# A change to a kernel

A Trainium2 kernel in raw Bass. Each change is traced through the code before it is run; then its result is given, and at the end why.

## The inputs

The reference program's inputs, by name, type and shape:

~~~text
L0_attn_x: float32 [1, 4096, 256]
L0_attn_w_in: float32 [512, 256]
L0_attn_b_in: float32 [512]
L0_attn_A: float32 [256, 64]
L0_attn_Bm: float32 [256, 64]
L0_attn_Cm: float32 [256, 64]
L0_attn_Dv: float32 [256]
L0_attn_w_out: float32 [256, 256]
L0_attn_b_out: float32 [256]
L0_attn_g_norm: float32 [256]
L0_ffn_wg: float32 [256, 8]
L0_ffn_w1: float32 [8, 256, 1024]
L0_ffn_b1: float32 [8, 1024]
L0_ffn_w2: float32 [8, 1024, 256]
L0_ffn_b2: float32 [8, 256]
L1_attn_Wq_down: float32 [256, 1024]
L1_attn_Wk_down: float32 [256, 1024]
L1_attn_Wv_down: float32 [256, 1024]
L1_attn_Wq_up_c: float32 [64, 8]
L1_attn_Wq_up_e: float32 [64, 8]
L1_attn_Wk_up_c: float32 [64, 8]
L1_attn_Wk_up_e: float32 [64, 8]
L1_attn_Wv_up: float32 [64, 16]
L1_attn_Wc: float32 [256, 256]
L1_ffn_input_ids: int32 [2, 128]
L1_ffn_gate_w: float32 [16, 256]
L1_ffn_gate_b: float32 [16]
L1_ffn_w13: float32 [16, 256, 256]
L1_ffn_w2: float32 [16, 256, 128]
L1_ffn_w13_s: float32 [256, 256]
L1_ffn_w2_s: float32 [256, 128]
~~~

## The kernel

This version passes the check below. Parts that the changes do not touch are left out, as marked.

~~~python
from contextlib import ExitStack
import concourse.bass as bass
from concourse import mybir
P = 128
ACT = mybir.ActivationFunctionType
ALU = mybir.AluOpType
AX = mybir.AxisListType
F32 = mybir.dt.float32
BF16 = mybir.dt.bfloat16
U32 = mybir.dt.uint32
F32R = mybir.dt.float32r
T = 4096
D = 256
DH = D // P
TS = 2
TP = T // TS
NS = 64
# ... lines 18 to 29 stand in the diff
CAP = K_MOE * ((T + E_MOE - 1) // E_MOE)
SLOTS = E_MOE * CAP
RMS_EPS = 1e-6
LN_EPS = 1e-5
HIGH, LOW = 0, 1
SPLIT = ((HIGH, HIGH), (LOW, HIGH), (HIGH, LOW))
class Parts:
    pass
class Steps:
    def __init__(self, sem, base=0):
        self.sem, self.base, self.n = sem, base, 0
    def link(self, eng, ins):
        self.n += 1
        ins.then_inc(self.sem, 1)
        eng.wait_ge(self.sem, self.base + self.n)
def project_in(nc, k, a):
    with ExitStack() as ctx:
        sb, sem = k.sbuf(ctx), k.stage_sem
        xT = sb("xsT", [P, DH, TP])
        sq = sb("xsq", [P, 2, DH, CH])
        rms = sb("rms", [P, 2, CH])
        sig = sb("gate_sig", [P, 2, CH])
# ... lines 52 to 69 stand in the diff
                sp.dma_start(xT[:, :, c * CH:(c + 1) * CH],
                             a["xs_T"].rearrange("(h p) t -> p h t", p=P)[:, :, c * CH:(c + 1) * CH]).then_inc(x_in[c], 16)
                if c == 0:
                    sp.dma_start(g[:, :], a["g_norm"].rearrange("(h p) -> p h", p=P),
                                 allow_slow_non_contiguous=True).then_inc(gb_in, 16)
# ... lines 75 to 109 stand in the diff
                dve.wait_ge(x_in[c], 16)
                if c >= 2:
                    dve.wait_ge(meansq, c - 1)
                dve.tensor_tensor(sq[:, c % 2, :, :], xT[:, :, cols], xT[:, :, cols], ALU.mult).then_inc(squares, 1)
            for c in range(NC):
                cols = slice(c * CH, (c + 1) * CH)
                dve.wait_ge(root, c + 1)
                dve.reciprocal(rms[:, c % 2, :], rms[:, c % 2, :]).then_inc(inv_ready, 1)
                dve.wait_ge(inv_ready, c + 1)
# ... lines 119 to 135 stand in the diff
            pe.wait_ge(const_ready, 5)
            for c in range(NC):
                pe.wait_ge(squares, c + 1)
                for h in range(DH):
# ... lines 140 to 334 stand in the diff
        block = loc.enter_context(nc.Block())
        @block.sync
        def _(sp):
            sp.dma_start(k.xpT[:, :, WARM:WARM + TP], a["x_proj"].rearrange("(h p) t -> p h t", p=P)).then_inc(back, 16)
            sp.wait_ge(back, 16)
def scan_steps(nc, k, a):
    U = 8
    with ExitStack() as ctx:
        sb, sem = k.sbuf(ctx), k.stage_sem
        h = sb("seq_h", [P, 2, DH, NS])
        ha = sb("seq_ha", [P, 2, DH, NS])
        u = sb("seq_u", [P, 2, DH, NS])
        junk = sb("seq_junk", [P, NS])
        xs = sb("seq_x", [P, DH, U])
        ys = sb("seq_y", [P, DH, U])
        zeroed, x_slab, ha_ready, u_ready, h_ready, y_ready, y_saved = (sem("seq_" + n) for n in (
            "zeroed", "x_slab", "ha_ready", "u_ready", "h_ready", "y_ready", "y_saved"))
        block = ctx.enter_context(nc.Block())
# ... lines 353 to 385 left out
        def _(act):
            with act.Fori(0, TP // U) as i:
                for t in range(U):
                    act.wait_ge(u_ready, i * U + t + 1)
                    act.activation(h[:, t % 2, :, :], u[:, t % 2, :, :], ACT.Tanh).then_inc(h_ready, 1)
# ... lines 391 to 395 left out
LNG = 4
class Norm:
# ... lines 398 to 402 left out
        added, aggregated, _, _, _ = k.ln_sems
# ... lines 404 to 409 left out
    def root(self, act, g):
        k = self.k
        _, aggregated, root, _, _ = k.ln_sems
        act.wait_ge(aggregated, NT // LNG * self.turn + g + 1)
        act.activation(k.rstd[:, g * LNG:(g + 1) * LNG], k.moments[:, g * LNG:(g + 1) * LNG, 1], ACT.Sqrt,
                       bias=k.eps[:, 1:2]).then_inc(root, 1)
    def apply(self, dve, g):
        k = self.k
        _, _, root, inv, normed = k.ln_sems
        dve.wait_ge(root, NT // LNG * self.turn + g + 1)
        dve.reciprocal(k.rstd[:, g * LNG:(g + 1) * LNG], k.rstd[:, g * LNG:(g + 1) * LNG]).then_inc(inv, 1)
        dve.wait_ge(inv, NT // LNG * self.turn + g + 1)
        for n in range(g * LNG, (g + 1) * LNG):
            last = dve.tensor_scalar(k.stream[:, n, :], k.stream[:, n, :], k.moments[:, n, 0:1], k.rstd[:, n:n + 1],
                                     ALU.subtract, ALU.mult)
        last.then_inc(normed, 1)
    def wait(self, eng, g):
        eng.wait_ge(self.k.ln_sems[4], NT // LNG * self.turn + g + 1)
NG_LN = NT // LNG
def project_out(nc, k, a, fold):
    norm = Norm(k)
    assert CH == LNG * P
    with ExitStack() as ctx:
        sb, sem = k.sbuf(ctx), k.stage_sem
        w = sb("w_out_sb", [P, DH, D])
        bo = sb("b_out_sb", [P, D])
        wg = sb("wg_sb", [P, DH, E_MOE])
# ... lines 437 to 466 stand in the diff
        def _(dve):
            NC = TP // CH
            for c in range(NC):
                cols = slice(c * CH, (c + 1) * CH)
                for h in range(DH):
                    dve.tensor_tensor(k.gateT[:, h, cols], k.xpT[:, h, WARM + c * CH:WARM + (c + 1) * CH],
                                      k.gateT[:, h, cols], ALU.mult).then_inc(z_ready, 1)
            for i in range(NPAIR):
                if i * 2 % LNG == 0:
                    dve.wait_ge(biased, i * 2 // LNG + 1)
                dve.wait_ge(projected, i + 1)
                pair = k.stream[:, 2 * i:2 * i + 2, :]
                dve.tensor_tensor(pair, pair, ps[:, i % 4, 0:D].unsqueeze(1).to_broadcast([P, 2, D]), ALU.add).then_inc(added, 1)
# ... lines 480 to 550 left out
        block = loc.enter_context(nc.Block())
        @block.gpsimd
        def _(pool):
            pool.iota(iota_i[:, :], pattern=[[1, 16]], base=0, channel_multiplier=0).then_inc(made, 1)
            pool.memset(k.before[:, :], 1.0).then_inc(tri, 1)
            pool.wait_ge(tri, 1)
            pool.affine_select(out=k.before[:, :], in_=k.before[:, :], compare_op=ALU.is_ge, fill=0.0,
                               base=-1, pattern=[[1, P]], channel_multiplier=-1).then_inc(tri, 1)
        @block.vector
        def _(dve):
            dve.wait_ge(made, 1)
            dve.tensor_copy(k.iota[:, :], iota_i[:, :]).then_inc(made, 1)
def route_tokens(nc, k, a, fold):
    with ExitStack() as ctx:
        sb, sem = k.sbuf(ctx), k.stage_sem
# ... lines 566 to 574 left out
        slot = sb("route_slot", [P, K_MOE, NT])
# ... lines 576 to 579 left out
        ps = k.psum
        block = ctx.enter_context(nc.Block())
        @block.sync
        def _(sp):
            fold["store"](sp)
        @block.gpsimd
        def _(pool):
            fold["lows"](pool)
        @block.tensor
        def _(pe):
            fold["tensor"](pe)
            pe.wait_ge(step, 4)
            pe.matmul(ps[:, 6, 0:2 * P], k.before[:, :], pairs[:, :, :, :], start=True, stop=True)
            pe.matmul(ps[:, 5, 0:2 * P], k.ones[:, :], pairs[:, :, :, :], start=True, stop=True).then_inc(prefixed, 1)
        @block.scalar
        def _(act):
            fold["scalar"](act)
            act.wait_ge(gap, 1)
            act.activation(k.gate[:, 1, :], k.gate[:, 0, :], ACT.Exp).then_inc(es, 1)
# ... lines 599 to 653 left out
def experts(nc, k, a):
    ST = CAP // P
    HT = HID // P
    G = CH // P
# ... lines 658 to 661 left out
        sb, sem = k.sbuf(ctx), k.stage_sem
# ... lines 663 to 671 left out
        b1 = sb("b1_sb", [P, E_MOE, HT])
        b2 = sb("b2_sb", [P, E_MOE, D])
        b1e = sb("b1_now", [P, HT])
        b_in, b1_ready, x_in, w1_in, w2_in, w1_high, w1_low, w2_high, w2_low = (sem("moe_" + n) for n in (
            "biases", "b1_ready", "x_in", "w1_in", "w2_in", "w1_high", "w1_low", "w2_high", "w2_low"))
        turned, x_high, x_low, hidden, relued, hid_high, hid_low, summed, saved, y_out, y_free = (sem("moe_" + n) for n in (
            "turned", "x_high", "x_low", "hidden", "relued", "hid_high", "hid_low", "summed", "saved", "y_out", "y_free"))
        ps = k.psum
        block = ctx.enter_context(nc.Block())
# ... lines 681 to 690 left out
            def load_x(e):
                sp.dma_start(xe[:, :, :], a["inbox"][bass.ds(e * CAP, CAP), :].rearrange("(s p) d -> p s d", p=P)).then_inc(x_in, 16)
# ... lines 693 to 830 left out
LAT = 64
NCH = T // CH
QT = CH // P
# ... lines 834 to 838 left out
    sb, sem = k.sbuf(ctx), k.sem
# ... lines 840 to 845 left out
    zeroed, down_in, up_in, folded, copied, turned, high, low = (sem("fold_" + n) for n in (
        "zeroed", "down_in", "up_in", "folded", "copied", "turned", "high", "low"))
    def load(sp):
        for w, src in enumerate((a["wq_down_T"], a["wk_down_T"], a["wv_down_T"])):
# ... lines 850 to 899 left out
def combine_and_project(nc, k, a):
    R = 12
    XR = 3
    NU = NCH * 2
    TURN, QKV = 2, 5
    PLAIN, ROT = 0, 1
    norm = Norm(k)
    with ExitStack() as ctx:
        sb, sem = k.sbuf(ctx), k.stage_sem
        xT = sb("x2_T", [P, 2, DH, XR * CH], F32R)
# ... lines 910 to 914 left out
        parts = sb("qk_split", [P, 2, 2, 2, CH], F32R)
        fetched = [sem(f"fetched{r}") for r in range(R)]
        first, added, turned, x_high, x_low = (sem("combine_" + n) for n in ("first", "added", "turned", "high", "low"))
# ... lines 918 to 920 left out
        projected, high, low = ([sem(f"qkv_{n}{r}") for r in (PLAIN, ROT)] for n in ("projected", "high", "low"))
        v_ones = sem("qkv_v_ones")
        stored = [[sem(f"qkv_stored{r}{b}") for b in (0, 1)] for r in (PLAIN, ROT)]
        ps = k.psum
        def columns(part, i):
            at = i % (2 * XR) * 2 * P
            return xT[:, part, :, at:at + 2 * P].rearrange("c h (p j) -> c h j p", j=2)
        def turn_bank(h):
            return ps[:, 7, h * 2 * P:(h + 1) * 2 * P].rearrange("c (j p) -> c j p", j=2)
        def bank(m, r, rot=0):
# ... lines 931 to 935 left out
        block = ctx.enter_context(nc.Block())
# ... lines 937 to 988 left out
            def project(out, weights, column, w, cols):
                for n, (wp, xp) in enumerate(SPLIT):
                    for h in range(DH):
                        last = pe.matmul(out, weights[:, wp, w, h, column:column + P], xT[:, xp, h, cols],
                                         start=(n == 0 and h == 0), stop=(n == 2 and h == DH - 1))
                return last
# ... lines 995 to 1077 left out
            def add(n, c):
                if c == 0:
                    dve.wait_ge(fetched[n % R], 32 * (n // R + 1))
                else:
                    dve.wait_ge(first, n + 1)
                dve.scalar_tensor_tensor(k.stream[:, n, :], got[:, n % R, c, :], k.gate[:, c, n:n + 1], k.stream[:, n, :],
                                         ALU.mult, ALU.add).then_inc(added if c else first, 1)
# ... lines 1085 to 1129 left out
MIDDLE = ((0, 7), (1, 6), (2, 5), (3, 4))
RISING = ((0, 1), (2, 3), (4, 5), (6, 7))
NPH = NH // 2
NSEG = NPH * len(MIDDLE)
SEGMENTS = RISING + (NPH - 2) * MIDDLE + RISING[::-1]
# ... lines 1135 to 1138 left out
S_BANKS = WIDE_S * RING_S
RING_ST = 7 - S_BANKS
# ... lines 1141 to 1145 left out
    rows = [(n, x, i, m) for n in range(NSEG) for x, qc in enumerate(SEGMENTS[n])
            for i in range(QT * qc, QT * qc + QT) for m in range(qc + 1)]
# ... lines 1148 to 1157 left out
    units, rows = attention_units()
# ... lines 1159 to 1163 left out
    pe, half, act, dve = 0, [0, 0], 0, 0
# ... lines 1165 to 1171 left out
        half[j] = begin + 30 + 0.42 * columns + (110 if diag else 0)
# ... lines 1173 to 1232 left out
        start, _, kind, x = min((c for c in can if c[0] <= soonest + SOON), key=lambda c: c[1])
# ... lines 1234 to 1268 left out
    units, rows = attention_units()
    plan_pe, plan_act, plan_dve, _ = attention_plan()
# ... lines 1271 to 1288 left out
        sb, sem = k.sbuf(ctx), k.stage_sem
# ... lines 1290 to 1303 left out
        consts, cleared, ones_in = (sem("at_" + n) for n in ("consts", "cleared", "ones_in"))
# ... lines 1305 to 1311 left out
        ps = k.psum
        block = ctx.enter_context(nc.Block())
# ... lines 1314 to 1551 left out
        sb, sem = k.sbuf(ctx), k.stage_sem
        wc = sb("wc_sb", [P, DH, D])
        loaded, projected, added = (sem("pa_" + n) for n in ("loaded", "projected", "added"))
        x_turned, high, low = (sem("x3_" + n) for n in ("turned", "high", "low"))
        ps = k.psum
        block = ctx.enter_context(nc.Block())
        @block.sync
        def _(sp):
            sp.dma_start(wc[:, :, :], a["wc"].rearrange("(h p) e -> p h e", p=P)).then_inc(loaded, 16)
# ... lines 1561 to 1585 left out
        def _(act):
            def turn(g):
                for i in range(g * PAIRS_LN, (g + 1) * PAIRS_LN):
                    act.wait_ge(x_turned, i + 1)
                    act.activation(xT[:, HIGH, :, i * 2 * P:(i + 1) * 2 * P],
                                   ps[:, 2 + i % 2, :].rearrange("c (h t) -> c h t", h=DH), ACT.Copy).then_inc(high, 1)
            for n in range(NT):
                if n % LNG == 2 and n // LNG >= 1:
                    norm.root(act, n // LNG - 1)
                if n % LNG == 3 and n // LNG >= 2:
                    turn(n // LNG - 2)
            norm.root(act, NG_LN - 1)
            turn(NG_LN - 2)
            turn(NG_LN - 1)
# ... lines 1600 to 1628 left out
        sb, sem = k.sbuf(ctx), k.stage_sem
# ... lines 1630 to 1642 left out
        loaded, logits, scored, step = (sem("we_" + n) for n in ("loaded", "logits", "scored", "step"))
        ps = k.psum
        block = ctx.enter_context(nc.Block())
        @block.sync
        def _(sp):
            sp.dma_start(wg[:, :, :], a["gate_w_T"].rearrange("(h p) e -> p h e", p=P)).then_inc(loaded, 16)
            sp.dma_start(gb[:, :], a["gate_b"].partition_broadcast(P)).then_inc(loaded, 16)
# ... lines 1650 to 1665 left out
        def _(act):
            act.wait_ge(loaded, 32)
            act.activation(wg_part[:, HIGH, :, :], wg[:, :, :], ACT.Copy).then_inc(w_split, 1)
            for c in range(NCH):
                act.wait_ge(l_chunk, c + 1)
                act.activation(logits_T[:, c * CH:(c + 1) * CH], ps[0:NE, c % 4, :], ACT.Copy).then_inc(l_copied, 1)
            act.wait_ge(logits, 1)
            act.activation(scores[:, :, :], ps[:, 4, :].rearrange("p (n e) -> p n e", e=NE), ACT.Sigmoid).then_inc(scored, 1)
# ... lines 1674 to 1700 left out
def swiglu_experts(nc, k, a, xT, out):
# ... lines 1702 to 1704 left out
    with ExitStack() as ctx:
        sb, sem = k.sbuf(ctx), k.stage_sem
        w_raw = k.attnT[:, 0, 0:WCOLS + D]
        w_part = sb("w_part", [P, 2, 2, WCOLS + D], F32R)
        sig = sb("sig", [P, 2, CH])
# ... lines 1710 to 1712 left out
        w_in, w_high, w_low, stored = (sem("sw_" + n) for n in ("w_in", "w_high", "w_low", "stored"))
        up_done, sig_done, t_done, full, high, low, down_done, added = (sem("sw_" + n) for n in (
            "up", "sig", "t", "full", "high", "low", "down", "added"))
        ps = k.psum
        block = ctx.enter_context(nc.Block())
# ... lines 1718 to 1772 left out
        def _(act):
# ... lines 1774 to 1777 left out
            def sigmoid(e, b, c):
# ... lines 1779 to 1787 left out
            def first():
# ... lines 1789 to 1803 left out
        def _(pool):
            def weights(e, b):
                pool.wait_ge(w_high, e + 1)
                pool.tensor_tensor(w_part[:, b, LOW, :], w_raw[:, :], w_part[:, b, HIGH, :].bitcast(F32), ALU.subtract).then_inc(w_low, 1)
            pool.sem_inc(w_low, 1)
            weights(0, 0)
            with pool.Fori(0, NE // 2) as i:
                weights(2 * i + 1, 1)
                weights(2 * i + 2, 0)
        @block.vector
        def _(dve):
# ... lines 1815 to 1828 left out
            def first():
# ... lines 1830 to 1850 left out
def build_program(nc, a, out):
    with ExitStack() as ctx:
        k = Parts()
        k.passing = []
        def stage_sem(name):
            k.passing.append(nc.alloc_semaphore(name=name))
            return k.passing[-1]
        k.stage_sem = stage_sem
        k.sem = lambda name: nc.alloc_semaphore(name=name)
        k.sbuf = lambda c: (lambda name, shape, dt=F32: c.enter_context(nc.sbuf_tensor(name, shape, dt)))
        sb = k.sbuf(ctx)
        k.psum = ctx.enter_context(nc.psum_tensor("psum", [P, 8, CH], F32))
        k.stream = sb("stream", [P, NT, D])
        k.ident = sb("ident", [P, P])
        k.ones = sb("ones", [P, P])
        k.zeros = sb("zeros", [P, D])
        k.eps = sb("eps", [P, 2])
        k.stats = sb("stats", [P, NT, 6])
        k.moments = sb("moments", [P, NT, 2])
        k.rstd = sb("rstd", [P, NT])
# ... lines 1871 to 1877 stand in the diff
        k.gate = sb("gate", [P, K_MOE, NT])
# ... lines 1879 to 1886 left out
def build_attention(nc, k, a, out):
    with ExitStack() as ctx:
        sb = k.sbuf(ctx)
# ... lines 1890 to 1894 left out
        with ExitStack() as inner:
            si = k.sbuf(inner)
# ... lines 1897 to 1901 left out
        xT = sb("x3_T", [P, 2, DH, T], F32R)
        project_attention(nc, k, a, xT)
        free_semaphores(nc, k)
        k.comb = sb("comb", [P, NEX, NT])
        weigh_experts(nc, k, a, xT)
        swiglu_experts(nc, k, a, xT, out)
def build_scan(nc, k, a):
    with ExitStack() as scan:
        ss = k.sbuf(scan)
        k.xpT, k.gateT = ss("xpT", [P, DH, XW]), ss("gateT", [P, DH, TP])
# ... lines 1912 to 1919 stand in the diff
            reload_x(nc, k, a)
# ... lines 1921 to 1924 left out
        with ExitStack() as routing:
            a["fold_parts"] = nc.dram_tensor("fold_parts", [P, 2 * 3 * DH * D], F32).ap()
            a["rot_parts"] = nc.dram_tensor("rot_parts", [P, 2 * 2 * DH * P], F32).ap()
# ... lines 1928 to 1966 left out
    for name, (shape, dt) in SCRATCH.items():
# ... lines 1968 to 1972 left out
~~~

## The check

Each version is built for the chip and then run in the instruction-level simulator with its race detector on. The run must end, and the outputs must be finite and agree with the reference within bounds. A version can fail by a data race, a semaphore race, a deadlock, NaN or inf, wrong values, a read of memory that it has not written, or a refusal by the build. The simulator fills memory that was never written with NaN and refuses most reads of bytes that still belong to an earlier tile.

## Change 1, to the kernel above

~~~diff
--- before.py
+++ after.py
@@ -18,12 +18,16 @@
 NT = T // P
 NPAIR = TP // P
 CH = 512
-CHUNKS = 8
+CHUNKS = 16
 LEN = TP // CHUNKS
 WARM = 20
-BL = 12
-RING_X = 4
-XW = WARM + TP + LEN - BL + 2 * BL
+XW = WARM + TP + LEN
+BX = 4
+BY = 16
+JR, RR = 16, 8
+SEGMENTS = ((0, 8), (8, 32), (32, (WARM + LEN) // BX))
+SEG_ORDER = (0, 2, 1)
+HELD = 32
 E_MOE = 8
 K_MOE = 2
 HID = 1024
@@ -52,18 +56,33 @@
         w = sb("w_in_sb", [P, DH, 2 * D])
         g = sb("g_norm_sb", [P, DH])
         b = sb("b_in_sb", [P, 2 * DH])
-        w_in, gb_in = sem("w_in_in"), sem("gb_in")
+        cm = sb("cm_sb", [P, DH, NS])
+        bexp = sb("b_spread_out", [P, 2, 2, DH, DH, NS], F32R)
+        w_in, gb_in, bm_in, ab_in = sem("w_in_in"), sem("gb_in"), sem("bm_in"), sem("ab_in")
         x_in = [sem(f"xsT_in{c}") for c in range(TP // CH)]
         const_ready, squares, meansq, root, scaled = (sem(n) for n in (
             "ones_ready", "squares_ready", "meansq_ready", "root_ready", "scaled_ready"))
         inv_ready, projected, drained, sigmoid, gated = (sem(n) for n in (
             "inv_rms_ready", "xz_ready", "xz_drained", "gate_sigmoid", "gate_done"))
-        cm = sb("cm_sb", [P, DH, NS])
-        ab_in, csum, copied, a_copied = (sem(n) for n in ("ab_in", "csum_ready", "csum_copied", "a_copied"))
-        diag = k.stream[:, :, :].rearrange("p n c -> p (n c)").rearrange("p (s q) -> p s q", s=NS)
+        cleared, b_zero, b_high, b_low, b_saved = (sem(n) for n in (
+            "x_rows_cleared", "b_rows_zero", "b_high", "b_low", "b_rows_saved"))
+        summed, copied, y_zero, x_high, x_low = (sem(n) for n in (
+            "csum_ready", "csum_copied", "y_weights_zero", "x_high", "x_low"))
         NC = TP // CH
+        NX = DH * NC
         ps = k.psum
         block = ctx.enter_context(nc.Block())
+        held = k.stream[:, :, :].rearrange("p n c -> p (n c)").rearrange("p (b q h e) -> p b q h e", q=2, h=DH, e=BX * CHUNKS)
+        late = sq[:, :, :, :].rearrange("p i h c -> p (i h c)").rearrange("p (b q h e) -> p b q h e", q=2, h=DH, e=BX * CHUNKS)
+        def x_parts(i):
+            b0, b1 = SEGMENTS[i]
+            return held[:, b0:b1] if b1 <= HELD else late[:, 0:b1 - b0]
+        def x_part(i, part, h):
+            return x_parts(i)[:, :, part, h, :].rearrange("p b (t c) -> p b t c", c=CHUNKS)
+        def x_steps(i, h):
+            b0, b1 = SEGMENTS[i]
+            over = k.xpT[:, h, b0 * BX:b0 * BX + TP].rearrange("p (c l) -> p c l", l=LEN)[:, :, 0:(b1 - b0) * BX]
+            return over.rearrange("p c (b t) -> p b t c", t=BX)
         @block.sync
         def _(sp):
             for c in range(NC):
@@ -75,35 +94,47 @@
                     sp.dma_start(b[:, :], a["b_in"].rearrange("(e p) -> p e", p=P),
                                  allow_slow_non_contiguous=True).then_inc(gb_in, 16)
                     sp.dma_start(w[:, :, :], a["w_in_T"].rearrange("(h p) e -> p h e", p=P)).then_inc(w_in, 16)
-            for dst, src in ((k.A, a["A"]), (k.B, a["Bm"]), (cm, a["Cm"])):
+                    sp.dma_start(k.B[:, :, :], a["Bm"].rearrange("(h p) s -> p h s", p=P)).then_inc(bm_in, 16)
+            for dst, src in ((k.A, a["A"]), (cm, a["Cm"])):
                 sp.dma_start(dst[:, :, :], src.rearrange("(h p) s -> p h s", p=P)).then_inc(ab_in, 16)
             sp.dma_start(k.Dv[:, :], a["Dv"].rearrange("(h p) -> p h", p=P), allow_slow_non_contiguous=True).then_inc(ab_in, 16)
-            sp.wait_ge(k.zeros_ready, 1)
-            for e in range(8):
-                sp.dma_start(a["inbox"][e * 1024:(e + 1) * 1024, :].rearrange("(s p) c -> p s c", p=P),
-                             k.zeros[:, :].unsqueeze(1).to_broadcast([P, 8, D])).then_inc(k.inbox_zeroed, 16)
-            sp.wait_ge(drained, DH * NC)
+            sp.wait_ge(b_low, DH)
+            sp.dma_start(a["b_rows"], bexp[:, :, :, :, :, :].rearrange("p u q h g s -> p (u q h g s)").bitcast(F32)).then_inc(b_saved, 16)
+            sp.wait_ge(b_saved, 16)
+            for j in range(JR):
+                sp.dma_start(k.Bw[RR * j:RR * j + RR, :, :].bitcast(F32),
+                             a["b_rows"].rearrange("(m j) (r e) -> j r m e", j=JR, r=RR)[j]).then_inc(k.b_in, 16)
+            sp.wait_ge(x_low, DH)
+            for u in range(2):
+                save_x(sp, k, a, 0, u, x_parts(0))
+            sp.wait_ge(cleared, 2)
+            sp.wait_ge(k.rows_saved[0], 32)
+            for blk in range(2):
+                load_x_rows(sp, k, a, blk)
+            for n, i in enumerate(SEG_ORDER[1:]):
+                sp.wait_ge(x_low, DH * (n + 2))
+                for u in range(2):
+                    save_x(sp, k, a, i, u, x_parts(i))
             sp.dma_start(a["x_proj"].rearrange("(h p) t -> p h t", p=P), k.xpT[:, :, WARM:WARM + TP]).then_inc(k.x_saved, 16)
-            sp.wait_ge(ab_in, 64)
+            sp.wait_ge(ab_in, 48)
+            sp.wait_ge(k.rows_saved[len(SEGMENTS) - 1], 32)
         @block.gpsimd
         def _(pool):
             pool.memset(k.ident[:, :], 0.0).then_inc(const_ready, 1)
             pool.memset(k.ones[:, :], 1.0).then_inc(const_ready, 1)
             pool.memset(k.eps[:, 0:1], RMS_EPS).then_inc(const_ready, 1)
             pool.memset(k.eps[:, 1:2], LN_EPS).then_inc(const_ready, 1)
-            pool.memset(k.zeros[:, :], 0.0).then_inc(k.zeros_ready, 1)
             pool.wait_ge(const_ready, 4)
             pool.affine_select(out=k.ident[:, :], in_=k.ident[:, :], compare_op=ALU.not_equal, fill=1.0,
                                base=0, pattern=[[-1, P]], channel_multiplier=1).then_inc(const_ready, 1)
-            pool.wait_ge(const_ready, 5)
-            pool.wait_ge(copied, 1)
-            for s in range(0, NS, 16):
-                pool.tensor_tensor(diag[:, s:s + 16, :], k.ident[:, :].unsqueeze(1).to_broadcast([P, 16, P]),
-                                   k.csum[:, 0, s:s + 16].unsqueeze(2).to_broadcast([P, 16, P]), ALU.mult).then_inc(k.diags, 1)
+            pool.memset(bexp[:, :, :, :, :, :].bitcast(F32), 0.0).then_inc(b_zero, 1)
+            for i in range(2):
+                pool.memset(k.X[:, i, :, :, :].bitcast(F32), 0.0).then_inc(cleared, 1)
+            pool.memset(k.Wy[:, :, :], 0.0).then_inc(y_zero, 1)
+            pool.memset(k.zeros[:, :], 0.0).then_inc(k.zeros_ready, 1)
         @block.vector
         def _(dve):
-            dve.memset(k.xpT[:, :, 0:WARM], 0.0)
-            dve.memset(k.xpT[:, :, WARM + TP:], 0.0)
+            dve.memset(k.xpT[:, :, 0:WARM], 0.0).then_inc(drained, 1)
             dve.wait_ge(gb_in, 32)
             for c in range(NC):
                 cols = slice(c * CH, (c + 1) * CH)
@@ -119,17 +150,31 @@
                 for h in range(DH):
                     dve.scalar_tensor_tensor(xT[:, h, cols], xT[:, h, cols], g[:, h:h + 1], rms[:, c % 2, :],
                                              ALU.mult, ALU.mult).then_inc(scaled, 1)
-                if c == NC - 1:
-                    dve.wait_ge(csum, 1)
-                    dve.tensor_copy(k.csum[:, 0, :], ps[:, 1, 0:NS]).then_inc(copied, 1)
-                    dve.tensor_copy(k.csum[:, 1, :], ps[:, 1, 0:NS]).then_inc(copied, 1)
-                    dve.tensor_copy(ps[:, 0, 0:DH * NS].rearrange("p (h s) -> p h s", h=DH), k.A[:, :, :]).then_inc(a_copied, 1)
+                if c == 1:
+                    dve.wait_ge(b_high, DH)
+                    for h in range(DH):
+                        dve.tensor_tensor(bexp[:, LOW, :, h, h, :], k.B[:, h, :].unsqueeze(1).to_broadcast([P, 2, NS]),
+                                          bexp[:, HIGH, :, h, h, :].bitcast(F32), ALU.subtract).then_inc(b_low, 1)
+            dve.wait_ge(meansq, NC)
+            for n, i in enumerate(SEG_ORDER):
+                for h in range(DH):
+                    dve.wait_ge(x_high, DH * n + h + 1)
+                    dve.tensor_tensor(x_part(i, LOW, h).bitcast(F32R), x_steps(i, h), x_part(i, HIGH, h), ALU.subtract).then_inc(x_low, 1)
+            dve.wait_ge(summed, 1)
+            dve.tensor_copy(k.A2[:, :], ps[:, 0, 0:P]).then_inc(copied, 1)
+            dve.tensor_copy(k.csum[:, 0, :], ps[:, 2, 0:NS]).then_inc(copied, 1)
+            dve.tensor_copy(k.csum[:, 1, :], ps[:, 2, 0:NS]).then_inc(copied, 1)
+            dve.wait_ge(y_zero, 1)
+            for h in range(DH):
+                rows = slice(h * NS, (h + 1) * NS)
+                spots = k.Wy[rows, :, :].rearrange("p t m -> p (t m)")[:, h:h + (BY - 1) * (2 * BY + DH) + 1:2 * BY + DH]
+                dve.tensor_copy(spots, ps[rows, 1, 0:1].to_broadcast([NS, BY])).then_inc(copied, 1)
             for c in range(NC):
                 cols = slice(c * CH, (c + 1) * CH)
                 for h in range(DH):
                     n = c * DH + h
                     dve.wait_ge(sigmoid, n + 1)
-                    dve.scalar_tensor_tensor(k.gateT[:, h, cols], ps[:, 4 + n % 2, :], b[:, DH + h:DH + h + 1],
+                    dve.scalar_tensor_tensor(k.gateT[:, h, cols], ps[:, 4 + n % 4, :], b[:, DH + h:DH + h + 1],
                                              sig[:, n % 2, :], ALU.add, ALU.mult).then_inc(gated, 1)
         @block.tensor
         def _(pe):
@@ -140,195 +185,224 @@
                     last = pe.matmul(ps[:, c, :], k.ones[:, :], sq[:, c % 2, h, :], start=(h == 0), stop=(h == DH - 1))
                 last.then_inc(meansq, 1)
             pe.wait_ge(w_in, 16)
+            def project(e, c, bank):
+                for h in range(DH):
+                    last = pe.matmul(ps[:, bank, :], w[:, h, e * P:(e + 1) * P], xT[:, h, c * CH:(c + 1) * CH],
+                                     start=(h == 0), stop=(h == DH - 1))
+                last.then_inc(projected, 1)
             for c in range(NC):
-                if c == 1:
-                    pe.wait_ge(ab_in, 64)
-                    pe.wait_ge(root, NC)
-                    for h in range(DH):
-                        last = pe.matmul(ps[:, 1, 0:NS], k.ones[:, :], cm[:, h, :], start=(h == 0), stop=(h == DH - 1))
-                    last.then_inc(csum, 1)
-                cols = slice(c * CH, (c + 1) * CH)
                 pe.wait_ge(scaled, DH * (c + 1))
-                for e in range(2 * DH):
-                    bank = 6 + e if e < DH else 4 + (e - DH)
-                    if c >= 1:
-                        if e < DH:
-                            pe.wait_ge(drained, DH * (c - 1) + e + 1)
-                        else:
-                            pe.wait_ge(gated, DH * (c - 1) + e - DH + 1)
-                    for h in range(DH):
-                        last = pe.matmul(ps[:, bank, :], w[:, h, e * P:(e + 1) * P], xT[:, h, cols],
-                                         start=(h == 0), stop=(h == DH - 1))
-                    last.then_inc(projected, 1)
+                for e in range(DH):
+                    n = c * DH + e
+                    if n >= 4:
+                        pe.wait_ge(drained, 1 + n - 3)
+                    project(e, c, 4 + n % 4)
+            pe.wait_ge(ab_in, 48)
+            pe.wait_ge(root, NC)
+            pe.transpose(ps[:, 0, 0:P], k.A[:, :, :].rearrange("p h s -> p (h s)"), k.ident[:, :])
+            for h in range(DH):
+                pe.matmul(ps[:, 2, 0:NS], k.ones[:, :], cm[:, h, :], start=(h == 0), stop=(h == DH - 1))
+            for rows in (slice(0, NS), slice(NS, P)):
+                for h in range(DH):
+                    last = pe.matmul(ps[rows, 1, 0:1], cm[:, h, :], k.ones[:, 0:1], start=(h == 0), stop=(h == DH - 1))
+            last.then_inc(summed, 1)
+            for c in range(NC):
+                for e in range(DH):
+                    n = c * DH + e
+                    if n < 4:
+                        pe.wait_ge(drained, 1 + NX - 4 + n + 1)
+                    else:
+                        pe.wait_ge(gated, n - 3)
+                    project(DH + e, c, 4 + n % 4)
         @block.scalar
         def _(act):
             act.wait_ge(const_ready, 5)
             for c in range(NC):
                 act.wait_ge(meansq, c + 1)
+                if c == 2:
+                    act.wait_ge(bm_in, 16)
+                    act.wait_ge(b_zero, 1)
+                    for h in range(DH):
+                        act.activation(bexp[:, HIGH, :, h, h, :], k.B[:, h, :].unsqueeze(1).to_broadcast([P, 2, NS]), ACT.Copy).then_inc(b_high, 1)
                 if c >= 2:
                     act.wait_ge(scaled, DH * (c - 1))
                 act.activation(rms[:, c % 2, :], ps[:, c, :], ACT.Sqrt, bias=k.eps[:, 0:1], scale=1.0 / D).then_inc(root, 1)
-            for c in range(NC):
-                cols = slice(c * CH, (c + 1) * CH)
-                for e in range(2 * DH):
-                    act.wait_ge(projected, 2 * DH * c + e + 1)
-                    if e < DH:
-                        act.activation(k.xpT[:, e, WARM + c * CH:WARM + (c + 1) * CH], ps[:, 6 + e, :], ACT.Identity, bias=b[:, e:e + 1]).then_inc(drained, 1)
-                    else:
-                        n = c * DH + e - DH
-                        if n >= 2:
-                            act.wait_ge(gated, n - 1)
-                        act.activation(sig[:, n % 2, :], ps[:, 4 + n % 2, :], ACT.Sigmoid, bias=b[:, e:e + 1]).then_inc(sigmoid, 1)
+            for n in range(NX):
+                c, e = n // DH, n % DH
+                act.wait_ge(projected, n + 1)
+                act.activation(k.xpT[:, e, WARM + c * CH:WARM + (c + 1) * CH], ps[:, 4 + n % 4, :], ACT.Identity, bias=b[:, e:e + 1]).then_inc(drained, 1)
+            act.wait_ge(drained, 1 + NX)
+            act.wait_ge(meansq, NC)
+            for i in SEG_ORDER:
+                for h in range(DH):
+                    act.activation(x_part(i, HIGH, h).bitcast(F32R), x_steps(i, h), ACT.Copy).then_inc(x_high, 1)
+            for n in range(NX):
+                e = n % DH
+                act.wait_ge(projected, NX + n + 1)
+                if n >= 2:
+                    act.wait_ge(gated, n - 1)
+                act.activation(sig[:, n % 2, :], ps[:, 4 + n % 4, :], ACT.Sigmoid, bias=b[:, DH + e:DH + e + 1]).then_inc(sigmoid, 1)
+def save_x(eng, k, a, i, u, parts):
+    b0, b1 = SEGMENTS[i]
+    rows = 2 * DH * BX * CHUNKS
+    eng.dma_start(a["x_rows"][b0:b1, :, u * rows:(u + 1) * rows].rearrange("b p e -> p b e"),
+                  parts.rearrange("p b q h e -> p b (q h e)")).then_inc(k.rows_saved[i], 16)
+def load_x_rows(sp, k, a, blk):
+    for j in range(JR):
+        sp.dma_start(k.X[RR * j:RR * j + RR, blk % 2, :, j, :].bitcast(F32),
+                     a["x_rows"][blk].rearrange("(m j) (r e) -> j r m e", j=JR, r=RR)[j]).then_inc(k.rows_in[blk % 2], 16)
 def scan_chunks(nc, k, a):
-    GW = CHUNKS * NS
-    NB = (WARM + LEN) // BL
-    B0 = WARM // BL
-    T0 = WARM % BL
-    NLOOP = 5
-    CUT = 48
-    GROUPS = ((slice(0, 1), slice(0, CUT)), (slice(1, 2), slice(0, CUT)), (slice(0, 2), slice(CUT, NS)))
-    NG = len(GROUPS)
+    STEPS = WARM + LEN
+    NBX = STEPS // BX
+    NBY = LEN // BY
+    G = 4
+    GD = P // G
+    GW = GD * CHUNKS
+    POOL_D = 88
+    RING = 3
     with ExitStack() as ctx:
         sb, sem = k.sbuf(ctx), k.stage_sem
-        hist = sb("h_hist", [P, 2, BL, DH, GW])
-        diag = k.stream[:, :, :].rearrange("p n c -> p (n c)").rearrange("p (s q) -> p s q", s=NS)
-        xb = sb("x_times_b", [P, RING_X, DH, GW])
-        xs = sb("x_slab", [P, 2, DH, CHUNKS, BL])
-        warm = sb("warm_end", [P, DH, GW])
-        diff = sb("seam_diff", [P, DH, NS, CHUNKS - 1])
+        hist = sb("h_ring", [P, RING, P, CHUNKS])
+        ha = sb("h_times_a", [P, P, CHUNKS])
+        warm = sb("warm_end", [P, P, CHUNKS])
+        yT = sb("y_turned", [P, CHUNKS, 2 * BY])
         count = sb("seam_count", [P, 1])
-        xs_ready, xb_ready, ha_ready, u_ready, h_ready, y_done, y_taken, h_zero, warm_kept = (
-            sem("ch_" + n) for n in ("xs", "xb", "ha", "u", "h", "y_done", "y_taken", "h_zero", "warm"))
+        xb_ready, pool_ha, dve_ha, u_ready, h_ready, y_step, y_turned, y_taken, warm_kept = (
+            sem("ch_" + n) for n in ("xb", "pool_ha", "dve_ha", "u", "h", "y_step", "y_turned", "y_taken", "warm"))
         compared, counted, summed, told = (sem("ch_" + n) for n in ("compared", "counted", "summed", "told"))
+        k.x_in = [sem(f"po_x_in{g}") for g in range(NG_LN)]
         ps = k.psum
-        ha, A = ps[:, 3:5, :], ps[:, 0, 0:DH * NS].rearrange("p (h s) -> p h s", h=DH)
+        pool_parts = [(32 * g, min(32 * g + 32, POOL_D)) for g in range(G) if 32 * g < POOL_D]
+        NPP = len(pool_parts)
         block = ctx.enter_context(nc.Block())
-        def part(tile, i):
-            halves, states = GROUPS[i]
-            return tile.rearrange("p h (s c) -> p h s c", s=NS)[:, halves, states, :]
-        def over_chunks(tile, i):
-            halves, states = GROUPS[i]
-            shape = [P, halves.stop - halves.start, states.stop - states.start, CHUNKS]
-            return tile[:, halves, states].unsqueeze(3).to_broadcast(shape)
-        def u(i):
-            if i < DH:
-                return ps[:, 5 + i, 0:CUT * CHUNKS].rearrange("p (h s c) -> p h s c", h=1, c=CHUNKS)
-            return ps[:, 7, 0:DH * (NS - CUT) * CHUNKS].rearrange("p (h s c) -> p h s c", h=DH, c=CHUNKS)
+        def u(g):
+            return ps[:, 4 + g, :].rearrange("p (d c) -> p d c", c=CHUNKS)
+        def state(t, d0, d1):
+            return hist[:, t % RING, d0:d1, :]
+        @block.sync
+        def _(sp):
+            loaded = 0
+            for blk in range(2, NBX):
+                for i, (b0, b1) in enumerate(SEGMENTS):
+                    if b0 == blk and i:
+                        sp.wait_ge(k.rows_saved[i], 32)
+                sp.wait_ge(xb_ready, G * BX * (blk - 1))
+                load_x_rows(sp, k, a, blk)
+                if blk >= 12 and loaded < NG_LN:
+                    for i in range(1, len(SEGMENTS)):
+                        if loaded == 0:
+                            sp.wait_ge(k.rows_saved[i], 32)
+                    rows = slice(loaded * LNG // 2, (loaded + 1) * LNG // 2)
+                    sp.dma_start(k.stream[:, :, :].rearrange("p (i j) c -> p i (j c)", j=2)[:, rows, :],
+                                 a["x"].rearrange("(i p j) c -> p i (j c)", p=P, j=2)[:, rows, :]).then_inc(k.x_in[loaded], 16)
+                    if loaded == 0:
+                        sp.wait_ge(k.zeros_ready, 1)
+                    sp.dma_start(a["inbox"][loaded * 1024:(loaded + 1) * 1024, :].rearrange("(s p) c -> p s c", p=P),
+                                 k.zeros[:, :].unsqueeze(1).to_broadcast([P, 8, D])).then_inc(k.inbox_zeroed, 16)
+                    loaded += 1
+        @block.tensor
+        def _(pe):
+            def products(t):
+                blk, tl = t // BX, t % BX
+                if tl == 0:
+                    pe.wait_ge(k.rows_in[blk % 2], 16 * JR * (blk // 2 + 1))
+                for g in range(G):
+                    if t:
+                        pe.wait_ge(h_ready, G * (t - 1) + g + 1)
+                    for m in (2 * g, 2 * g + 1):
+                        half = (m % 2) * JR * CHUNKS
+                        last = pe.matmul(ps[:, 4 + g, half:half + JR * CHUNKS], k.Bw[:, m, :],
+                                         k.X[:, blk % 2, m, :, tl * CHUNKS:(tl + 1) * CHUNKS], start=True, stop=True)
+                    last.then_inc(xb_ready, 1)
+            def outputs(t):
+                n = t - WARM
+                by, tl = n // BY, n % BY
+                if tl == 0 and by >= 2:
+                    pe.wait_ge(y_turned, by - 1)
+                pe.wait_ge(h_ready, G * (t + 1))
+                for g in range(G):
+                    last = pe.matmul(ps[GD * g:GD * (g + 1), 1 + by % 2, :], k.Wy[:, tl, :],
+                                     state(t, GD * g, GD * (g + 1)).rearrange("p d c -> p (d c)"), start=(tl == 0), stop=(tl == BY - 1))
+                last.then_inc(y_step, 1)
+            pe.wait_ge(k.b_in, 16 * JR)
+            for t in range(STEPS + 1):
+                if t < STEPS:
+                    products(t)
+                if t - 1 >= WARM:
+                    outputs(t - 1)
+            pe.wait_ge(counted, 1)
+            pe.matmul(ps[:, 4, 0:1], k.ones[:, :], count[:, :], start=True, stop=True).then_inc(summed, 1)
+        @block.gpsimd
+        def _(pool):
+            for t in range(1, STEPS):
+                for g, (d0, d1) in enumerate(pool_parts):
+                    pool.wait_ge(h_ready, G * (t - 1) + g + 1)
+                    pool.tensor_tensor(ha[:, d0:d1, :], state(t - 1, d0, d1),
+                                       k.A2[:, d0:d1].unsqueeze(2).to_broadcast([P, d1 - d0, CHUNKS]), ALU.mult).then_inc(pool_ha, 1)
         @block.vector
         def _(dve):
-            dve.memset(hist[:, 1, BL - 1, :, :], 0.0).then_inc(h_zero, 1)
-            def columns(B):
-                return k.xpT[:, :, bass.ds(B * BL, TP)].rearrange("p h (c l) -> p h c l", l=LEN)[:, :, :, 0:BL]
-            def steps(B, slot):
-                for t in range(BL):
-                    prev = hist[:, slot, t - 1] if t else hist[:, 1 - slot, BL - 1]
-                    for i in range(NG):
-                        n = NG * BL * B + NG * t + i
-                        if isinstance(n, int) and n < NG:
-                            dve.wait_ge(h_zero, 1)
-                        else:
-                            dve.wait_ge(h_ready, n - NG + 1)
-                        dve.tensor_tensor(part(ha, i), part(prev, i), over_chunks(A, i), ALU.mult).then_inc(ha_ready, 1)
-                    for i in range(NG):
-                        n = NG * BL * B + NG * t + i
-                        dve.wait_ge(xb_ready, n + 1)
-                        dve.wait_ge(ha_ready, n + 1)
-                        dve.tensor_tensor(u(i), part(ha, i), part(xb[:, t % RING_X], i), ALU.add).then_inc(u_ready, 1)
-            def take_y(B, bank, first=0):
-                dve.wait_ge(y_done, B - B0 + 1)
-                cols = columns(B)
-                for h in range(DH):
-                    y = ps[:, 1 + bank, 0:BL * DH * CHUNKS].rearrange("p (t h c) -> p h c t", t=BL, h=DH)[:, h, :, first:]
-                    last = dve.scalar_tensor_tensor(cols[:, h, :, first:], cols[:, h, :, first:], k.Dv[:, h:h + 1], y, ALU.mult, ALU.add)
-                last.then_inc(y_taken, 1)
-            for B in range(NLOOP):
-                steps(B, B % 2)
-                if B > B0:
-                    if B == B0 + 1:
+            def decay(t):
+                dve.wait_ge(h_ready, G * t)
+                dve.tensor_tensor(ha[:, POOL_D:P, :], state(t - 1, POOL_D, P),
+                                  ps[:, 0, POOL_D:P].unsqueeze(2).to_broadcast([P, P - POOL_D, CHUNKS]), ALU.mult).then_inc(dve_ha, 1)
+            def add(t, g):
+                dve.wait_ge(xb_ready, G * t + g + 1)
+                if g < NPP:
+                    dve.wait_ge(pool_ha, NPP * (t - 1) + g + 1)
+                if GD * (g + 1) > POOL_D:
+                    dve.wait_ge(dve_ha, t)
+                dve.tensor_tensor(u(g), u(g), ha[:, GD * g:GD * (g + 1), :], ALU.add).then_inc(u_ready, 1)
+            def turn_y(by):
+                dve.wait_ge(y_step, BY * (by + 1))
+                if by:
+                    dve.wait_ge(y_taken, by)
+                dve.transpose(yT[:, :, :], ps[:, 1 + by % 2, :].rearrange("p (d c) -> p c d", c=CHUNKS)).then_inc(y_turned, 1)
+            def take_y(by, h):
+                dve.wait_ge(y_turned, by + 1)
+                cols = k.xpT[:, h, WARM:WARM + TP].rearrange("p (c l) -> p c l", l=LEN)[:, :, by * BY:(by + 1) * BY]
+                y = yT[:, :, :].rearrange("p c (t h) -> p c t h", h=DH)[:, :, :, h]
+                last = dve.scalar_tensor_tensor(cols, cols, k.Dv[:, h:h + 1], y, ALU.mult, ALU.add)
+                if h == DH - 1:
+                    last.then_inc(y_taken, 1)
+            for t in range(1, STEPS):
+                by, tl = (t - WARM) // BY - 1, (t - WARM) % BY
+                add(t, 0)
+                add(t, 1)
+                decay(t)
+                add(t, 2)
+                add(t, 3)
+                if by >= 0 and tl == 2:
+                    turn_y(by)
+                elif by >= 0 and tl in (4, 6):
+                    if by == 0:
                         dve.wait_ge(k.x_saved, 16)
-                    take_y(B - 1, (B - 1) % 2, T0 if B == B0 + 1 else 0)
-            with dve.Fori(0, (NB - NLOOP) // 2) as i:
-                for j in range(2):
-                    steps(2 * i + NLOOP + j, (NLOOP + j) % 2)
-                    take_y(2 * i + NLOOP + j - 1, (NLOOP + j - 1) % 2)
-            dve.wait_ge(h_ready, NG * (WARM + LEN))
-            dve.wait_ge(warm_kept, NG)
-            for g in range(DH):
-                last = dve.tensor_tensor(diff[:, g, :, :], warm[:, g, :].rearrange("p (s c) -> p s c", s=NS)[:, :, 1:],
-                                         hist[:, (NB - 1) % 2, BL - 1, g, :].rearrange("p (s c) -> p s c", s=NS)[:, :, 0:CHUNKS - 1], ALU.not_equal)
-            last.then_inc(compared, 1)
+                    take_y(by, (tl - 4) // 2)
+            dve.wait_ge(h_ready, G * STEPS)
+            dve.wait_ge(warm_kept, G)
+            diff = ha[:, :, :].rearrange("p d c -> p (d c)")[:, 0:P * (CHUNKS - 1)]
+            dve.tensor_tensor(diff.rearrange("p (d c) -> p d c", c=CHUNKS - 1), warm[:, :, 1:], state(STEPS - 1, 0, P)[:, :, 0:CHUNKS - 1],
+                              ALU.not_equal).then_inc(compared, 1)
+            turn_y(NBY - 1)
             dve.wait_ge(compared, 1)
-            dve.tensor_reduce(count[:, :], diff[:, :, :, :].rearrange("p h s c -> p (h s c)"), AX.X, ALU.add).then_inc(counted, 1)
-            take_y(NB - 1, (NB - 1) % 2)
+            dve.tensor_reduce(count[:, :], diff, AX.X, ALU.add).then_inc(counted, 1)
+            for h in range(DH):
+                take_y(NBY - 1, h)
             dve.wait_ge(summed, 1)
-            dve.tensor_copy(k.bad[:, :], ps[:, 7, 0:1]).then_inc(told, 1)
+            dve.tensor_copy(k.bad[:, :], ps[:, 4, 0:1]).then_inc(told, 1)
             dve.wait_ge(told, 1)
-        @block.gpsimd
-        def _(pool):
-            def products(B, slot):
-                pool.wait_ge(xs_ready, B + 1)
-                for t in range(BL):
-                    for i in range(NG):
-                        n = NG * BL * B + NG * t + i
-                        if not isinstance(n, int) or n >= NG * RING_X:
-                            pool.wait_ge(u_ready, n - NG * RING_X + 1)
-                        halves, states = GROUPS[i]
-                        out = part(xb[:, t % RING_X], i).rearrange("p h s c -> p h c s")
-                        shape = list(out.shape)
-                        x = xs[:, slot, halves, :, t].unsqueeze(3).to_broadcast(shape)
-                        b = k.B[:, halves, states].unsqueeze(2).to_broadcast(shape)
-                        pool.tensor_tensor(out, x, b, ALU.mult).then_inc(xb_ready, 1)
-            for B in range(3):
-                products(B, B % 2)
-            with pool.Fori(0, (NB - 3) // 2) as i:
-                for j in range(2):
-                    products(2 * i + 3 + j, (3 + j) % 2)
         @block.scalar
         def _(act):
-            def slab(B, slot):
-                src = k.xpT[:, :, bass.ds(B * BL, TP)].rearrange("p h (c l) -> p h c l", l=LEN)[:, :, :, 0:BL]
-                if not isinstance(B, int) or B >= 2:
-                    act.wait_ge(xb_ready, NG * BL * (B - 1))
-                act.activation(xs[:, slot, :, :, :], src, ACT.Copy).then_inc(xs_ready, 1)
-            def steps(B, slot):
-                for t in range(BL):
-                    if t == BL // 2 and not (isinstance(B, int) and B == NB - 1):
-                        slab(B + 1, 1 - slot)
-                    for i in range(NG):
-                        n = NG * BL * B + NG * t + i
-                        act.wait_ge(u_ready, n + 1)
-                        if isinstance(B, int) and B * BL + t == WARM - 1:
-                            act.activation(part(warm, i), u(i), ACT.Tanh).then_inc(warm_kept, 1)
-                        act.activation(part(hist[:, slot, t], i), u(i), ACT.Tanh).then_inc(h_ready, 1)
-            slab(0, 0)
-            for B in range(NLOOP):
-                if B >= B0 + 2:
-                    act.wait_ge(y_done, B - B0 - 1)
-                steps(B, B % 2)
-            with act.Fori(0, (NB - NLOOP) // 2) as i:
-                for j in range(2):
-                    act.wait_ge(y_done, 2 * i + NLOOP + j - B0 - 1)
-                    steps(2 * i + NLOOP + j, (NLOOP + j) % 2)
-        @block.tensor
-        def _(pe):
-            pe.wait_ge(k.diags, 4)
-            def outputs(B, j):
-                pe.wait_ge(h_ready, NG * BL * (B + 1))
-                for s in range(NS):
-                    last = pe.matmul(ps[:, 1 + j, 0:BL * DH * CHUNKS], diag[:, s, :],
-                                     hist[:, j, :, :, :].rearrange("p t h (s c) -> p (t h) s c", s=NS)[:, :, s, :],
-                                     start=(s == 0), stop=(s == NS - 1))
-                last.then_inc(y_done, 1)
-            for B in range(B0, NLOOP):
-                if B >= B0 + 2:
-                    pe.wait_ge(y_taken, B - B0 - 1)
-                outputs(B, B % 2)
-            with pe.Fori(0, (NB - NLOOP) // 2) as i:
-                for j in range(2):
-                    pe.wait_ge(y_taken, 2 * i + NLOOP + j - B0 - 1)
-                    outputs(2 * i + NLOOP + j, (NLOOP + j) % 2)
-            pe.wait_ge(counted, 1)
-            pe.matmul(ps[:, 7, 0:1], k.ones[:, :], count[:, :], start=True, stop=True).then_inc(summed, 1)
+            for t in range(STEPS):
+                if t - RING >= WARM:
+                    act.wait_ge(y_step, t - RING - WARM + 1)
+                for g in range(G):
+                    if t:
+                        act.wait_ge(u_ready, G * (t - 1) + g + 1)
+                    else:
+                        act.wait_ge(xb_ready, g + 1)
+                    if t == WARM - 1:
+                        act.activation(warm[:, GD * g:GD * (g + 1), :], u(g), ACT.Tanh).then_inc(warm_kept, 1)
+                    act.activation(state(t, GD * g, GD * (g + 1)), u(g), ACT.Tanh).then_inc(h_ready, 1)
 def reload_x(nc, k, a):
     with ExitStack() as loc:
         back = k.sem("x_back")
@@ -437,30 +511,21 @@
         xt = sb("route_xT", [P, 2, DH, CH])
         logits_T = sb("route_logits_T", [E_MOE, T])
         loaded, bo_in, biased, wg_in, z_ready, projected, added = (sem("po_" + n) for n in ("loaded", "bo_in", "biased", "wg_in", "z", "proj", "added"))
-        x_in = [sem(f"po_x_in{g}") for g in range(NG_LN)]
         turned, copied, l_done, l_copied, scored = (sem("route_" + n) for n in ("turned", "copied", "l_done", "l_copied", "scored"))
         ps = k.psum
         block = ctx.enter_context(nc.Block())
         @block.sync
         def _(sp):
-            def load_x(g):
-                rows = slice(g * LNG // 2, (g + 1) * LNG // 2)
-                sp.dma_start(k.stream[:, :, :].rearrange("p (i j) c -> p i (j c)", j=2)[:, rows, :],
-                             a["x"].rearrange("(i p j) c -> p i (j c)", p=P, j=2)[:, rows, :]).then_inc(x_in[g], 16)
             sp.dma_start(w[:, :, :], a["w_out_T"].rearrange("(h p) e -> p h e", p=P)).then_inc(loaded, 16)
             sp.dma_start(bo[:, :], a["b_out"].partition_broadcast(P)).then_inc(bo_in, 16)
-            load_x(0)
-            load_x(1)
             sp.dma_start(wg[:, :, :], a["wg"].rearrange("(h p) e -> p h e", p=P)).then_inc(wg_in, 16)
-            for g in range(2, NG_LN):
-                load_x(g)
             fold["load"](sp)
         @block.gpsimd
         def _(pool):
             fold["zeros"](pool)
             pool.wait_ge(bo_in, 16)
             for g in range(NG_LN):
-                pool.wait_ge(x_in[g], 16)
+                pool.wait_ge(k.x_in[g], 16)
                 tiles = k.stream[:, g * LNG:(g + 1) * LNG, :]
                 pool.tensor_tensor(tiles, tiles, bo[:, :].unsqueeze(1).to_broadcast([P, LNG, D]), ALU.add).then_inc(biased, 1)
         @block.vector
@@ -1871,7 +1936,6 @@
         k.ln_sems = [k.sem("ln_" + n) for n in ("stats", "aggregated", "root", "inv", "normed")]
         k.ln_turn = 0
         k.x_saved = k.sem("x_saved")
-        k.diags = k.sem("diags")
         k.zeros_ready, k.inbox_zeroed = k.sem("zeros_ready"), k.sem("inbox_zeroed")
         k.iota = sb("iota", [P, 16])
         k.before = sb("before", [P, P])
@@ -1912,8 +1976,19 @@
         k.Dv = ss("Dv_sb", [P, DH])
         k.bad = ss("bad", [P, 1], mybir.dt.int32)
         k.A, k.B, k.csum = (ss(n, [P, DH, NS]) for n in ("A_sb", "B_sb", "csum_sb"))
-        project_in(nc, k, a)
-        scan_chunks(nc, k, a)
+        k.rows_saved = [k.stage_sem(f"x_rows_saved{i}") for i in range(len(SEGMENTS))]
+        k.rows_in = [k.stage_sem(f"x_rows_in{i}") for i in range(2)]
+        k.b_in = k.stage_sem("b_rows_in")
+        a["x_rows"] = nc.dram_tensor("x_rows", [(WARM + LEN) // BX, P, RR * BX * CHUNKS], F32).ap()
+        a["b_rows"] = nc.dram_tensor("b_rows", [P, RR * P], F32).ap()
+        with ExitStack() as inner:
+            si = k.sbuf(inner)
+            k.X = si("x_spread", [P, 2, P // JR, JR, BX * CHUNKS], F32R)
+            k.Bw = si("b_spread", [P, P // JR, P], F32R)
+            k.A2 = si("a_turned", [P, P])
+            k.Wy = si("y_weights", [P, BY, 2 * BY])
+            project_in(nc, k, a)
+            scan_chunks(nc, k, a)
         seams = nc.values_load(k.bad[0:1, 0:1], min_val=0, max_val=P * D * NS)
         with nc.If(seams > 0):
             nc.all_engine_barrier()
~~~

### Trace

1. The hunks, in order.
 - Constants: `CHUNKS` 16, `XW` 2196, `BX`, `BY`, `JR`, `RR`, and new module names `SEGMENTS`, `SEG_ORDER`, `HELD`.
 - `project_in` allocations: `bexp`, semaphores, and views `held` over `k.stream` and `late` over `sq`.
 - Its sync queue: DRAM `b_rows`, `x_rows`; `k.Bw`, `k.X`; `k.rows_saved`, `k.rows_in`, `k.b_in`.
 - Its pool, vector, tensor and scalar queues: memsets of `bexp`, `k.X`, `k.Wy`; projection ring in banks 4 to 7; banks 0, 1, 2 for A and C sums; `drained` now also incremented by a memset.
 - `save_x`, `load_x_rows`, and a rewritten `scan_chunks`: banks 4 to 7 for u, 1 and 2 for y, 0 for A; a ring of 3 states.
 - `project_out`: x loads moved to the scan, under `k.x_in`.
 - `build_program` and `build_scan`: `k.diags` gone; row semaphores, DRAM tensors and four SBUF tensors added.

2. Projection ring. NX = 8. For n = 4 the PE waits `drained` 2, which is the memset plus drain 0, so bank 4 is free. For n = 7 it waits 5, drain 3. In the second pass n = 0 waits 1+8-4+0+1 = 6, drain 4, the last user of bank 4; n = 4 waits `gated` 1. Can the two sources of `drained` be confused? Scalar drains need `projected`, which needs `scaled`, issued on the vector queue after the memset; the Trainium skill (PSUM) calls that queue strict FIFO. This closes.

3. B parts. Scalar at c == 2 waits `bm_in` 16 and `b_zero` 1, then writes HIGH twice. Vector at c == 1 waits `b_high` 2. Scalar reaches c == 2 after root 0 and 1, needing only `meansq` 3, so there is no cycle. The sync queue waits `b_low` 2, stores 1024 floats per partition (RR * P = 1024), waits `b_saved` 16 and loads 16 groups of 8 partitions, filling all 128 of `k.Bw`.

4. The ring in the scan. For t = 1, group 0: the pool waits `h_ready` 1, the vector queue waits `xb_ready` 5 and `pool_ha` 1, scalar waits `u_ready` 1. Group 2 spans d 64 to 96, of which the pool supplies up to 88 and `decay` the rest; 96 > 88 adds the `dve_ha` wait. State slot t % 3 at t = 23 waits `y_step` 1, the output read of t = 20. Output block 2 waits `y_turned` 1, issued by vector at t = 38, before the PE needs it at t = 52. No cycle appears. PE products into bank 4+g wait `h_ready` for group g of t-1, so scalar has left the bank.

5. Y layout. The spots step 34 = 32 + 2, so row half h at step t has column 2t+h. The 32x32 transpose puts d on partitions, and `take_y` picks (t h). The result matches `k.xpT` channels.

6. Space. In bytes per partition, `k.X` is 65536, `hist` 24576, and `ha` and `warm` 8192 each. The old scan held 98304 for `hist` and 16384 for `xb`. The new total is smaller, so no limit is approached.

7. The row segments. The top of the file sets `SEGMENTS = ((0, 8), (8, 32), (32, (WARM + LEN) // BX))`, that is (0,8), (8,32), (32,37). Who else binds that name? The printed attention section, at column zero of the same file, has `SEGMENTS = RISING + (NPH - 2) * MIDDLE + RISING[::-1]`, and no hunk touches it. Both are module globals. Functions look a global up when called, and `build_program` is called after the module is loaded. So `project_in`, `save_x`, `scan_chunks` and `build_scan` all see the attention tuple.

8. Its values. `RISING = ((0, 1), (2, 3), (4, 5), (6, 7))`, so `SEGMENTS[0]` = (0,1), `[1]` = (2,3), `[2]` = (4,5). The length is 4 + 4(NPH-2) + 4 = 4 NPH, in agreement with `NSEG = NPH * len(MIDDLE)`. `NH` is left out, but for NPH of 2 or more the length is at least 8, and even NPH = 1 would not give 3.

9. Do shapes refuse this at build? `x_parts(0)` is `held[:, 0:1]` and `x_steps` takes 4 steps per chunk; segments 2 and 1 likewise give one block each, all with b1 <= 32. The save's source and destination both have one block. Every shape agrees, so these lines build. `k.rows_saved` becomes 4 NPH semaphores; the full semaphore count cannot be formed from the printed lines.

10. The sync queue of `project_in`, run with these values. It saves block 0, and `rows_saved[0]` reaches 32. It waits `cleared` 2 and `rows_saved[0]` 32, then calls `load_x_rows` for blk 0 and 1. `x_rows[1]` was never written: only blocks 0, 4 and 2 are ever saved. That DMA copies unwritten DRAM into `k.X[:, 1]`. No engine instruction of this block reads `k.X` afterwards.

11. The queue goes on: `for n, i in enumerate(SEG_ORDER[1:])` saves i = 2 and i = 1, incrementing `rows_saved[2]` and `rows_saved[1]` to 32 each. `x_low` reaches 6, so those waits pass. Then comes `sp.wait_ge(k.rows_saved[len(SEGMENTS) - 1], 32)`. With length at least 8 this is index 7 or higher. The only increment is in `save_x`, as `k.rows_saved[i]` with i in `SEG_ORDER = (0, 2, 1)`. The semaphore stays at 0 and the wait never ends, on every schedule. The author intended index 2.

12. Does anything release it? The scan's own waits on `rows_saved` come later, and no other printed line increments these semaphores. The block of `project_in` cannot finish on its sync queue.

13. The moved x loads: `k.x_in` is taken from `stage_sem`. Whether lines 1921 to 1924 free stage semaphores before `project_out` is left out, and the run does not get that far. Stream reuse waits for the row saves by the same list, so it is also beyond the hang.

14. Weighing. Two faults share one cause, the shadowed `SEGMENTS`. The DMA load of unwritten `x_rows[1]` is met earlier, but it is only a copy, and whether the simulator stops at a DMA of unwritten DRAM is not settled by the code. The wait on a semaphore nobody increments is certain. The forecast is that the version fails by hanging at the end of `project_in`'s sync queue, with a never-written read as the main alternative.

Verdict before the run: it deadlocks (chance of passing: 3 in 100).

### Result

The version produced NaN or inf.

~~~text
NonfiniteError: x_rows has 4096 nan elements, 100%
~~~

## Trying a fix

Steps 7 and 10 found it. The 4096 NaN elements of `x_rows` are one `j` load of block 1: 8 `r` × 8 `m` × `BX * CHUNKS` = 64. The row table needs its own name; attention's `SEGMENTS` stays, since left-out lines may use it.

~~~diff
--- before.py
+++ after.py
@@ -26,5 +26,5 @@
 BY = 16
 JR, RR = 16, 8
-SEGMENTS = ((0, 8), (8, 32), (32, (WARM + LEN) // BX))
+ROW_SEGMENTS = ((0, 8), (8, 32), (32, (WARM + LEN) // BX))
 SEG_ORDER = (0, 2, 1)
 HELD = 32
@@ -76,10 +76,10 @@
         late = sq[:, :, :, :].rearrange("p i h c -> p (i h c)").rearrange("p (b q h e) -> p b q h e", q=2, h=DH, e=BX * CHUNKS)
         def x_parts(i):
-            b0, b1 = SEGMENTS[i]
+            b0, b1 = ROW_SEGMENTS[i]
             return held[:, b0:b1] if b1 <= HELD else late[:, 0:b1 - b0]
         def x_part(i, part, h):
             return x_parts(i)[:, :, part, h, :].rearrange("p b (t c) -> p b t c", c=CHUNKS)
         def x_steps(i, h):
-            b0, b1 = SEGMENTS[i]
+            b0, b1 = ROW_SEGMENTS[i]
             over = k.xpT[:, h, b0 * BX:b0 * BX + TP].rearrange("p (c l) -> p c l", l=LEN)[:, :, 0:(b1 - b0) * BX]
             return over.rearrange("p c (b t) -> p b t c", t=BX)
@@ -118,5 +118,5 @@
             sp.dma_start(a["x_proj"].rearrange("(h p) t -> p h t", p=P), k.xpT[:, :, WARM:WARM + TP]).then_inc(k.x_saved, 16)
             sp.wait_ge(ab_in, 48)
-            sp.wait_ge(k.rows_saved[len(SEGMENTS) - 1], 32)
+            sp.wait_ge(k.rows_saved[len(ROW_SEGMENTS) - 1], 32)
         @block.gpsimd
         def _(pool):
@@ -244,5 +244,5 @@
                 act.activation(sig[:, n % 2, :], ps[:, 4 + n % 4, :], ACT.Sigmoid, bias=b[:, DH + e:DH + e + 1]).then_inc(sigmoid, 1)
 def save_x(eng, k, a, i, u, parts):
-    b0, b1 = SEGMENTS[i]
+    b0, b1 = ROW_SEGMENTS[i]
     rows = 2 * DH * BX * CHUNKS
     eng.dma_start(a["x_rows"][b0:b1, :, u * rows:(u + 1) * rows].rearrange("b p e -> p b e"),
@@ -284,5 +284,5 @@
             loaded = 0
             for blk in range(2, NBX):
-                for i, (b0, b1) in enumerate(SEGMENTS):
+                for i, (b0, b1) in enumerate(ROW_SEGMENTS):
                     if b0 == blk and i:
                         sp.wait_ge(k.rows_saved[i], 32)
@@ -290,5 +290,5 @@
                 load_x_rows(sp, k, a, blk)
                 if blk >= 12 and loaded < NG_LN:
-                    for i in range(1, len(SEGMENTS)):
+                    for i in range(1, len(ROW_SEGMENTS)):
                         if loaded == 0:
                             sp.wait_ge(k.rows_saved[i], 32)
@@ -1977,5 +1977,5 @@
         k.bad = ss("bad", [P, 1], mybir.dt.int32)
         k.A, k.B, k.csum = (ss(n, [P, DH, NS]) for n in ("A_sb", "B_sb", "csum_sb"))
-        k.rows_saved = [k.stage_sem(f"x_rows_saved{i}") for i in range(len(SEGMENTS))]
+        k.rows_saved = [k.stage_sem(f"x_rows_saved{i}") for i in range(len(ROW_SEGMENTS))]
         k.rows_in = [k.stage_sem(f"x_rows_in{i}") for i in range(2)]
         k.b_in = k.stage_sem("b_rows_in")
~~~

With three segments, blocks 0 to 7 are saved before the loads of blocks 0 and 1, all 37 blocks get written, and the closing wait names index 2, which reaches 32. `held` fits 32 blocks and `late` fits the last 5. The scan now runs for the first time, so a race there may show; `k.x_in` crossing left-out lines that could free stage semaphores is the other risk. Passing is more likely than not. Chance of passing: 66 in 100.

The patched version passed the check.

The run confirms that the row table under its own name passes the check; the patched version was not run on a chip. The patch cures the fault and gives up nothing of the change. "left-out lines may use it" guessed where the printed `enumerate(SEGMENTS[n])` already uses the attention tuple. The risk named for `k.x_in` was a guess at left-out lines too, and the passing run did not show it.

## Why change 1 failed

The rule is Python's: a module-level name read inside a function is looked up at call time, so the last binding in the file serves every function that is called after the file is loaded. Before the change, of the printed lines, only the attention section bound this name; the old scan took its block counts from local names such as `NB` and `B0`.

A chip would be harmed, by the code: blocks outside 0, 2 and 4 are never produced, and `k.rows_saved[len(SEGMENTS) - 1]` waits on a semaphore nobody increments, so the queue would hang (not run). The simulator stopped earlier, at the load.

The trace in hindsight. Steps 7 to 10 reached the cause and the first bad access. Step 14 went wrong: "it is only a copy, and whether the simulator stops at a DMA of unwritten DRAM is not settled by the code". It then ranked the later wait first because it is certain. The load is just as certain, and stands before that wait on the same sync queue. The check states that never-written memory holds NaN and lists both NaN or inf and a read of memory that the version has not written as failures, so a full block of NaN as a DMA source deserved first rank. Step 10's remark that no engine instruction of the block reads `k.X` afterwards is true but does not clear the load: the message names `x_rows`, the source of the copy.

Step 8's formula 4 + 4(NPH-2) + 4 fails for NPH = 1, where Python gives 8 entries; its conclusion, never 3, stands. The hang of step 11 holds by the code but no run shows it.

To carry over. When a change adds a module-level constant to a long kernel file, search the whole file for another binding of the same name: a later one replaces the new value, and an earlier one is replaced by it. When that leaves two certain faults on one queue, forecast the one issued first, counting a DMA whose source was never written as a fault in itself.
